# A change to a kernel

A Trainium2 kernel in raw Bass. Each change is traced through the code before it is run; then its result is given, and at the end why.

## The inputs

The reference program's inputs, by name, type and shape:

~~~text
x: float32 [6250, 128]
src: int32 [106250]
dst: int32 [106250]
edge_attr_64: float32 [106250, 64]
edge_weight: float32 [106250]
L0_gnn_W1: float32 [128, 192]
L0_gnn_b1: float32 [128]
L0_gnn_W2: float32 [128, 128]
L0_gnn_b2: float32 [128]
L0_gnn_Wih: float32 [384, 128]
L0_gnn_bih: float32 [384]
L0_gnn_Whh: float32 [384, 128]
L0_gnn_bhh: float32 [384]
L1_gnn_W: float32 [128, 128]
L1_gnn_bias: float32 [128]
L2_gnn_W: float32 [128, 128]
L2_gnn_b: float32 [128]
L2_gnn_prelu_w: float32 [1]
L3_gnn_W1: float32 [128, 256]
L3_gnn_b1: float32 [256]
L3_gnn_W2: float32 [256, 256]
L3_gnn_b2: float32 [256]
L3_gnn_W3: float32 [256, 128]
L3_gnn_b3: float32 [128]
~~~

## The kernel

This version passes the check below. Parts that the changes do not touch are left out, as marked.

~~~python
from contextlib import ExitStack
import concourse.bass as bass
from concourse import mybir
P = 128
N = 6250
E = 106250
FD = 128
ED = 64
HID = 256
NB = (N + P - 1) // P
NP = NB * P
TS = 16
# ... lines 13 to 15 left out
TH = 4
W = 64
HS = T // TH
RING = 8
PAD_NODE = N
CB = 7
CHUNKS = NB // CB
EPS = 1e-5
VT = 20
NK = (NB + 1) // 2
NV = 5
SUBS = -(-NK // 2)
HALF = 7
STAGES = 3
GB = 4
# ... lines 31 to 35 left out
PER_GROUP = 17
EARLY_BY, LATE_BY = 1, 18
# ... lines 38 to 73 left out
def build(nc, a, out):
    with ExitStack() as ctx:
        def sb(name, shape, dt=F32, c=ctx):
            return c.enter_context(nc.sbuf_tensor(name, shape, dt))
        def ps(name, shape, c):
            return c.enter_context(nc.psum_tensor(name, shape, F32))
# ... lines 80 to 89 left out
        tables = [nc.dram_tensor(f"x_table{i}", [NP, 3 * FD], BF16).ap() for i in range(2)]
        tables += [nc.dram_tensor("x_table2", [NP, FD], F32).ap()]
        h_table = nc.dram_tensor("h_table", [NP, HID], F32).ap()
        m_table = nc.dram_tensor("m_table", [NP, FD], F32).ap()
# ... lines 94 to 119 left out
        l3w2 = sb("l3w2", [P, 2, HID])
# ... lines 121 to 126 left out
        rows_a = sb("rows_a", [P, 3 * NP // 2])
# ... lines 128 to 149 left out
        def planes_of(rows):
            return rows[:, 0:3 * NP // 2].bitcast(BF16).rearrange("p (b q f) -> p q b f", q=3, b=NB)
        def triples_of(rows):
            return rows[:, 0:3 * NP // 2].bitcast(BF16).rearrange("p (b c) -> p b c", b=NB)
        with ExitStack() as c:
# ... lines 155 to 176 left out
            with nc.Block() as block:
                @block.sync
                def _(sp):
# ... lines 180 to 186 left out
                    for to, name in loads:
                        sp.dma_start(to[:], a[name]).then_inc(weights_in, 16)
# ... lines 189 to 242 left out
                def _(pe):
# ... lines 244 to 249 left out
                    mm.then_inc(rep_done, 1)
# ... lines 251 to 256 left out
        with ExitStack() as c:
# ... lines 258 to 262 left out
            with nc.Block() as block:
                @block.sync
                def _(sp):
# ... lines 266 to 272 left out
                    sp.wait_ge(left_zero, 16 * (2 * NP // (2 * P)))
                @block.tensor
                def _(pe):
                    pe.wait_ge(xt_in, 16)
                    for q, (j, n) in enumerate(PG):
# ... lines 278 to 282 left out
                        mm.then_inc(p_mul, 1)
# ... lines 284 to 290 left out
        with ExitStack() as c:
# ... lines 292 to 322 left out
            hot = sb("hot", [P, 4, TH, W], F32, c)
# ... lines 324 to 336 left out
            pa = ps("pa", [P, 512], c)
# ... lines 338 to 344 left out
            hot_ready, step_sum, added = sem("hot_ready"), sem("step_sum"), sem("added")
# ... lines 346 to 349 left out
            NARROW = LOWS[0]
# ... lines 351 to 379 left out
            with nc.Block() as block:
                @block.vector
                def _(dve):
# ... lines 383 to 474 left out
                    def message_sum(j):
                        if j >= 4:
                            dve.wait_ge(step_sum, j // 2 - 1)
                        V.tensor_tensor(hot[:, j % 4], per_block(iota_row[:, 0:W], TH),
                                        per_row(local0[:, j * TH:(j + 1) * TH], W), ALU.is_equal).then_inc(hot_ready, 1)
                        dve.wait_ge(gathered[j % RING], 16 * TH * (j // RING + 1))
                        dve.wait_ge(edge_mul, j + 1)
                        V.tensor_tensor(msg[:, j % 4], pm[:, j % 2], ring[:, j % RING], ALU.add).then_inc(pre_done, 1)
                    def add_sums(i):
                        ats = [dve.value_load(first_i[0:1, 2 * i + h:2 * i + h + 1], min_val=0, max_val=NP) for h in range(2)]
                        if i:
                            dve.wait_ge(added, i)
                        dve.wait_ge(step_sum, i + 1)
                        to = [acc[:, bass.ds(at, W)] for at in ats]
                        chain.step(V.tensor_tensor(to[0], to[0], pa[:, 0:W], ALU.add))
                        V.tensor_tensor(to[1], to[1], pa[:, W:2 * W], ALU.add).then_inc(added, 1)
# ... lines 491 to 519 left out
                    dve.wait_ge(added, HS // 2)
# ... lines 521 to 580 left out
                def _(pe):
                    def ranks(u):
# ... lines 583 to 585 left out
                        at = ps_sort[:, 0:VT * NK].rearrange("p (t k) -> p t k", k=NK)
                        nc.tensor.matmul(at, tri_b[:], in_pair[:, :, 0:NK], start=True, stop=False)
                        for t in range(VT - 1):
                            mm = nc.tensor.matmul(at[:, t + 1:VT, :], ones_b[:],
                                                  in_pair[:, t:t + 1, 0:NK].to_broadcast([P, VT - 1 - t, NK]),
                                                  start=False, stop=(t == VT - 2))
                        mm.then_inc(ranked, 1)
                    def sort(u):
                        pe.wait_ge(lots_ready, 2 * u + 2)
                        for t in range(VT):
                            mm = nc.tensor.matmul(ps_sort[:, 0:NV * (NK + 1)], at_rank[:, :, t],
                                                  spread[:, t].rearrange("p v k -> p (v k)"),
                                                  start=(t == 0), stop=(t == VT - 1))
                        mm.then_inc(sorted_, 1)
                    def blocks(n):
# ... lines 601 to 608 left out
                        for j, k in enumerate(sub_pairs(s)):
# ... lines 610 to 614 left out
                            rows = hot_d[:, h, j0 + j, :]
# ... lines 616 to 624 left out
                            mm = nc.tensor.matmul(ps_deg[:, 64 + 4 * u:68 + 4 * u], rows, slots[:, u % 2, 2:NV + 1, k],
                                                  start=False, stop=False)
                            if u >= NARROW:
                                mm.then_inc(filled, 1)
                        if u < NARROW:
                            mm.then_inc(filled, 1)
# ... lines 631 to 634 left out
                        for j, k in enumerate(sub_pairs(s)):
                            for q in range(2):
                                if 2 * k + q < NB:
                                    half = hot_s[:, h, j0 + j, q * P:(q + 1) * P]
                                    for v in range(3):
                                        mm = nc.tensor.matmul(ps_mat[:, f % 3, (2 * j + q) * P:(2 * j + q + 1) * P], half,
                                                              hot_w[:, h, v, j0 + j, :], start=(v == 0), stop=(v == 2))
                        mm.then_inc(filled, 1)
                    def edge_part(j):
# ... lines 644 to 647 left out
                        for t in range(TH):
                            mm = nc.tensor.matmul(pm[:, j % 2, t * FD:(t + 1) * FD],
                                                  edge[:, i % 2, (h * TH + t) * P:(h * TH + t + 1) * P], w1eT[:],
                                                  start=True, stop=True)
                        mm.then_inc(edge_mul, 1)
                    def sum_part(i):
                        pe.wait_ge(msg_done, 2 * i + 2)
                        pe.wait_ge(hot_ready, 2 * i + 2)
                        if i:
                            pe.wait_ge(added, i)
                        for h in range(2):
                            j = 2 * i + h
                            for t in range(TH):
                                mm = nc.tensor.matmul(pa[:, h * W:(h + 1) * W], msg[:, j % 4, t * FD:(t + 1) * FD],
                                                      hot[:, j % 4, t, :], start=(t == 0), stop=(t == TH - 1))
                        mm.then_inc(step_sum, 1)
# ... lines 664 to 690 left out
                def _(act):
                    for n in range(UN):
                        (u, s), q = divmod(n, SUBS), n % STAGES
                        w = sub_cols(s)
                        if n >= STAGES:
                            act.wait_ge(staged_out[q], 16 * sum(stores(i) for i in range(q, n, STAGES)))
# ... lines 697 to 706 left out
                        to = st_cnt[:, q, 1, 0:w] if u < NARROW else st_wt[:, q, 0:w]
                        nc.scalar.copy(to, ps_mat[:, f % 3, 0:w]).then_inc(evicted, 1)
# ... lines 709 to 714 left out
                def _(pool):
# ... lines 716 to 724 left out
                def _(sp):
# ... lines 726 to 743 left out
                    for q in range(STAGES):
                        sp.wait_ge(staged_out[q], 16 * sum(stores(i) for i in range(q, UN, STAGES)))
# ... lines 746 to 749 left out
            with ExitStack() as c2:
                rec_t = sb("rec_t", [P, 8], F32, c2)
                near = sb("near", [P, 3], F32, c2)
# ... lines 753 to 770 left out
                with nc.Block() as block:
                    @block.sync
                    def _(sp):
# ... lines 774 to 780 left out
                    def _(pool):
# ... lines 782 to 791 left out
                    def _(pe):
# ... lines 793 to 797 left out
                        def a_tile(v, t):
# ... lines 799 to 805 left out
                            nc.tensor.matmul(pa[:, 0:P], row1[:], hot2[:, 1, :], start=False, stop=False).then_inc(rest_used, 1)
# ... lines 807 to 812 left out
                    def _(act):
# ... lines 814 to 816 left out
                    def _(dve):
# ... lines 818 to 820 left out
                        def a_tile(v, t):
                            taken_by(dve, rest_in, 16)
                            dve.sem_inc(rest_go, 1)
                            V.tensor_tensor(near[:], rec_t[:, 2:5], iota_blk[:, bass.ds(v, 1)].to_broadcast([P, 3]),
                                            ALU.subtract).then_inc(rest_near, 1)
# ... lines 826 to 834 left out
                        def at_end(v):
# ... lines 836 to 838 left out
                            to = acc[:, bass.ds(v * P, P)]
                            V.tensor_tensor(to, to, pa[:, 0:P], ALU.add).then_inc(rest_near, 1)
# ... lines 841 to 866 left out
        with ExitStack() as c:
# ... lines 868 to 871 left out
            small = sb("small_gru", [P, 4, CB], F32, c)
# ... lines 873 to 880 left out
            with nc.Block() as block:
                @block.tensor
                def _(pe):
                    for n in range(NB):
# ... lines 885 to 892 left out
                        for cols, terms in (
# ... lines 894 to 896 left out
                            for q, (node_part, wt) in enumerate(terms):
                                mm = nc.tensor.matmul(o[:, cols], node_part, wt, start=(q == 0),
                                                      stop=(q == len(terms) - 1))
                        mm.then_inc(conv_done, 1)
                @block.scalar
                def _(act):
                    for ch in range(CHUNKS):
                        at = 4 * ch
                        act.wait_ge(act_in, at + 1)
                        nc.scalar.activation(t1[:, :, 0:2 * FD], t1[:, :, 0:2 * FD], ACT.Sigmoid).then_inc(act_out, 1)
                        act.wait_ge(act_in, at + 2)
                        nc.scalar.activation(t1[:, :, 2 * FD:3 * FD], t1[:, :, 2 * FD:3 * FD], ACT.Tanh).then_inc(act_out, 1)
                        act.wait_ge(act_in, at + 3)
                        nc.scalar.activation(t1[:, :, 0:FD], y2[:, ch % 2], ACT.Square).then_inc(act_out, 1)
                        act.wait_ge(act_in, at + 4)
                        nc.scalar.activation(small[:, 2, :], small[:, 1, :], ACT.Sqrt).then_inc(act_out, 1)
                @block.sync
                def _(sp):
# ... lines 915 to 917 left out
                    for ch in range(CHUNKS + 2):
# ... lines 919 to 923 left out
                        if ch >= 2:
                            js = slice((ch - 2) * CB, (ch - 1) * CB)
# ... lines 926 to 933 left out
                def _(dve):
# ... lines 935 to 940 left out
                    for ch in range(CHUNKS):
                        js = slice(ch * CB, (ch + 1) * CB)
                        xc = x[:, js, :]
                        y = y2[:, ch % 2]
                        at = 4 * ch
# ... lines 946 to 958 left out
                        dve.wait_ge(act_out, at + 1)
                        chain.step(V.tensor_tensor(h_n, h_n, gate_r, ALU.mult))
                        V.tensor_tensor(i_n, i_n, h_n, ALU.add).then_inc(act_in, 1)
                        dve.wait_ge(act_out, at + 2)
# ... lines 963 to 969 left out
                        V.tensor_tensor(y, y, per_row(s_sum, FD), ALU.subtract).then_inc(act_in, 1)
                        dve.wait_ge(act_out, at + 3)
                        chain.step(V.tensor_reduce(s_var, t1[:, :, 0:FD], AX.X, ALU.add))
                        V.tensor_scalar(s_var, s_var, 1.0 / FD, EPS, ALU.mult, ALU.add).then_inc(act_in, 1)
                        dve.wait_ge(act_out, at + 4)
# ... lines 975 to 979 left out
                        chain.step(V.tensor_tensor(rest, y, planes[:, 0, js, :], ALU.subtract))
                        chain.step(V.tensor_copy(planes[:, 1, js, :], rest))
                        chain.step(V.tensor_tensor(rest, rest, planes[:, 1, js, :], ALU.subtract))
                        V.tensor_copy(planes[:, 2, js, :], rest).then_inc(rows_ready, 1)
                        dve.wait_ge(rows_ready, ch + 1)
        clear_sems()
        edge_ctx.close()
        rows_b = sb("rows_b", [P, 2 * NP])
# ... lines 988 to 994 stand in the diff
            stats = [given] if exact else [given[:, q] for q in range(3)]
            MDT = F32 if exact else BF16
            two = kind == "hidden2"
            wide = K * P
# ... lines 999 to 1004 stand in the diff
                each = dense / (len(low_groups) + 1)
                mixed = []
# ... lines 1007 to 1010 left out
            has_fwd = [g * GB >= low_n for g in products]
# ... lines 1012 to 1014 left out
            beside = [[] for _ in weights]
            so_far = 0
            for n, w in enumerate(weights):
                so_far += w
                done = sum(len(js) for js in beside)
                beside[n] = [j for j in range(done, min(low_js, so_far * low_js // usable))]
            assert sum(len(js) for js in beside) == low_js
            span = LAP if lows == 1 else low_n * P
            begun = [((p + 1) * CHKS + FIRST, g) for p, g in enumerate(products)]
            fwd_before = [sum(has_fwd[:p]) * CHKS + (ch if has_fwd[p] else 0) for p in range(len(products)) for ch in range(CHKS)]
# ... lines 1025 to 1035 stand in the diff
            tasks, starts = [g for _, g in begun], [n for n, _ in begun]
            TASKS = len(tasks)
            ENDS = starts[-1] + 5
            if lows == 1:
                for g, n in zip(tasks, starts):
# ... lines 1041 to 1049 stand in the diff
                rev = sb(f"rev_{name}", [P, REVS, CHK, GB * P], BF16, c) if both else None
                once = 1 if exact else 2
                sums = sb(f"sums_{name}", [P, once, K, GB * P], F32, c)
                lefts = 1 if two else 2
                left = sb(f"left_{name}", [P, lefts, K, GB * P], F32, c)
                diag = sb(f"diag_{name}", [P, 2, GB, P], F32, c)
                own = None if exact else sb(f"own_{name}", [P, 2, GB, P], F32, c)
                ys = 1 if kind in ("hidden", "hidden2") else 2
                y2 = sb(f"y_{name}", [P, ys, GB, Fo], F32, c)
                t1 = None if kind in ("hidden", "hidden2") else sb(f"t1_{name}", [P, GB, Fo], F32, c)
# ... lines 1060 to 1071 stand in the diff
                sums_room = sums_room[:, wide:]
                if not exact:
                    sums_room = sums_room.bitcast(BF16)
                hot2 = sums_room[:, 0:kinds * P].rearrange("p (q c) -> p q c", q=kinds)
                row2 = sums_room[:, kinds * P:kinds * (P + row_n)].rearrange("p (q c) -> p q c", q=kinds)
                po = ps(f"po_{name}", [P, 2, K, 512], c)
                pcs = 1 if exact and kind != "last" else 2
# ... lines 1079 to 1085 stand in the diff
                self_ready, taken = sem(f"self_ready_{name}"), sem(f"taken_{name}")
                left_in = [sem(f"left_in_{name}{q}") for q in range(2)]
                conv_done, conv_read = sem(f"conv_done_{name}"), sem(f"conv_read_{name}")
# ... lines 1089 to 1093 left out
                gathered = [sem(f"gathered_{name}{q}") for q in range(RL)]
                hot_ready, step_sum, added = sem(f"hot_ready_{name}"), sem(f"step_sum_{name}"), sem(f"added_{name}")
# ... lines 1096 to 1103 left out
                mid_ready, planes_ready = sem(f"mid_ready_{name}"), sem(f"planes_ready_{name}")
                near_at = 4 if both else 5 + lows
                EARLY = 2 if exact else CHKS + 1
                assert exact or sum(len(js) for js in beside[:EARLY - 1]) <= RL
                def blocks_in(g):
                    return min(GB, NB - g * GB)
                def nodes_of(g):
# ... lines 1111 to 1116 stand in the diff
                    return rounds, tiles
                def at_task(n):
                    return [(f, n - at) for f, at in enumerate(starts) if 0 <= n - at < 5]
                def steps_at(n):
                    return beside[n] if n < len(beside) else []
                with nc.Block() as block:
                    @block.sync
                    def _(sp):
# ... lines 1125 to 1146 left out
                    def _(pool):
                        def rest():
                            rounds, tiles = rest_counts(pool)
                            def a_round(v):
                                def a_tile(t):
                                    taken_by(pool, rest_go, 1)
                                    pool.sem_inc(passed, 1)
                                    for q in range(kinds):
                                        at = kinds - 1 - q
                                        pool.indirect_dma_start(
                                            row2[:, q, :], None, table,
                                            bass.IndirectOffsetOnAxis(rec_t[:, at:at + 1].bitcast(U32), 0)
# ... lines 1159 to 1162 left out
                            reg_loop(pool, rounds, a_round)
                        def rows_of_step(j):
                            if j >= RL:
# ... lines 1166 to 1172 stand in the diff
                        for j in range(ahead):
                            rows_of_step(j)
                        rest()
                        for j in range(ahead, low_js):
                            rows_of_step(j)
                    @block.tensor
                    def _(pe):
                        free_at_first(pe, rest_used)
                        def rest():
                            rounds, tiles = rest_counts(pe)
                            def a_round(v):
                                def a_tile(t):
                                    taken_by(pe, rest_got, 1)
                                    taken_by(pe, rest_hot, kinds)
                                    for q in range(kinds):
                                        for k in range(row_n // P):
                                            o = k if exact else 0
                                            mm = nc.tensor.matmul(pl[:, o * P:(o + 1) * P], row2[:, q, k * P:(k + 1) * P],
                                                                  hot2[:, q, :], start=False, stop=False)
                                    mm.then_inc(rest_used, 1)
# ... lines 1193 to 1195 left out
                                nc.tensor.matmul(pl[:, 0:wide], zero[:, 0:P], zero[:, 0:wide], start=False,
# ... lines 1197 to 1199 left out
                        def half_step(j):
                            pe.wait_ge(hot_ready, j + 1)
                            if exact:
# ... lines 1203 to 1215 stand in the diff
                            p, ch = divmod(n, CHKS)
                            g = products[p]
                            steps = steps_at(n)
# ... lines 1219 to 1227 left out
                            if ch == 0 and p >= 2:
                                pe.wait_ge(taken, sum(at < n for at in starts))
                            for j in range(CHK):
# ... lines 1231 to 1235 left out
                                for k in range(K):
                                    for q, rows in enumerate(stats):
                                        mm = nc.tensor.matmul(
# ... lines 1239 to 1241 left out
                                if j == CHK - 1:
                                    mm.then_inc(chunk_used, 1)
# ... lines 1244 to 1246 left out
                        def own_part(f, b, alone):
# ... lines 1248 to 1252 left out
                            for k in range(K):
                                for d in range(nb):
                                    rows = given[:, g * GB + d, k * P:(k + 1) * P] if exact else own[:, f % 2, d, :]
                                    mm = nc.tensor.matmul(po[:, b, k, d * P:(d + 1) * P], rows, diag[:, f % 2, d, :],
                                                          start=alone, stop=(alone or d == nb - 1))
                            mm.then_inc(summed, 1)
                        def conv(f):
# ... lines 1260 to 1264 left out
                            for d in range(blocks_in(tasks[f])):
                                o = pc[:, f % pcs, d * Fo:(d + 1) * Fo]
                                if kind == "last":
                                    mm = nc.tensor.transpose(o, sums[:, f % once, 0, d * P:(d + 1) * P], ident[:])
                                else:
                                    for k in range(K):
                                        mm = nc.tensor.matmul(o, sums[:, f % once, k, d * P:(d + 1) * P], wts[k],
                                                              start=(k == 0), stop=(k == K - 1))
                            mm.then_inc(conv_done, 1)
                        def turn(f):
                            pe.wait_ge(y_ready, f + 1)
                            for k in range(2):
                                for d in range(blocks_in(tasks[f])):
                                    mm = nc.tensor.transpose(pc[:, 0, (k * GB + d) * P:(k * GB + d + 1) * P],
                                                             y2[:, f % ys, d, k * P:(k + 1) * P], ident[:])
                            mm.then_inc(turned, 1)
                        def widths(f):
# ... lines 1282 to 1284 left out
                            for d in range(blocks_in(tasks[f])):
                                for k in range(2):
                                    mm = nc.tensor.matmul(pw[:, d * P:(d + 1) * P], y_t[:, k, d * P:(d + 1) * P],
                                                          l3w3[:, k, :], start=(k == 0), stop=(k == 1))
                            mm.then_inc(wide_done, 1)
# ... lines 1290 to 1308 left out
                    def _(act):
                        rounds, tiles = rest_counts(act)
                        free_at_first(act, rest_free)
                        def a_round(v):
# ... lines 1313 to 1318 left out
                            act.dma_start(left_sum[:, 0:K, bass.ds(v * P, P)], rest_s).then_inc(rest_out, 16)
# ... lines 1320 to 1322 left out
                        def load_left(f):
                            g = tasks[f]
                            nb = blocks_in(g)
                            if f >= lefts:
                                act.wait_ge(taken, f - lefts + 1)
                            act.dma_start(left[:, f % lefts, :, 0:nb * P], left_sum[:, 0:K, g * GB * P:(g * GB + nb) * P]
# ... lines 1329 to 1343 stand in the diff
                            act.wait_ge(rows_ready, f + 1)
                            if kind == "last":
                                if nb * P + g * GB * P <= N:
                                    act.dma_start(out[g * GB * P:(g * GB + nb) * P, :].rearrange("(b p) f -> p b f", p=P),
                                                  x[:, js, :]).then_inc(rows_out[f % 2], 16)
                                else:
                                    act.dma_start(out[g * GB * P:N, :], x[0:N - g * GB * P, g * GB, :]
# ... lines 1351 to 1359 left out
                        for n in range(ENDS):
# ... lines 1361 to 1365 left out
                            for f, piece in at_task(n):
# ... lines 1367 to 1379 left out
                                if kind in ("relu", "prelu", "last") and piece == 3:
                                    act.wait_ge(act_in, 2 * f + 2)
                                    nc.scalar.activation(small[:, 2, 0:nb], small[:, 1, 0:nb], ACT.Sqrt).then_inc(act_out, 1)
                                if piece == 4:
                                    store(f)
                        act.wait_ge(rows_out[0], 16 * ((TASKS + 1) // 2))
                        act.wait_ge(rows_out[1], 16 * (TASKS // 2))
                    @block.vector
# ... lines 1388 to 1393 stand in the diff
                            def a_round(v):
                                def a_tile(t):
                                    taken_by(dve, rest_in, 16)
                                    dve.sem_inc(rest_go, 1)
                                    V.tensor_tensor(near[:, 0:kinds], rec_t[:, near_at:near_at + kinds],
                                                    iota_blk[:, bass.ds(v, 1)].to_broadcast([P, kinds]),
                                                    ALU.subtract).then_inc(rest_near, 1)
# ... lines 1401 to 1408 left out
                                V.tensor_copy(rest_s, pl[:, 0:wide].rearrange("p (k c) -> p k c", c=P)).then_inc(rest_near, 1)
# ... lines 1410 to 1413 left out
                        def low_hots(j):
                            ts = slice(j * TH, (j + 1) * TH)
                            if j >= HL:
                                dve.wait_ge(step_sum, j - HL + 1)
                            V.tensor_tensor(hot[:, j % HL], per_block(iota_row[:, 0:W], TH), per_row(low_loc[:, ts], W),
                                            ALU.is_equal).then_inc(hot_ready, 1)
# ... lines 1420 to 1440 stand in the diff
                            if f >= 2:
                                dve.wait_ge(summed, f - 1)
                            mark = V.tensor_tensor(diag[:, f % 2, 0:nb, :], per_block(ident[:], nb),
                                                   per_row(self_n[:, js], P), ALU.mult)
                            if not exact:
                                mark = V.tensor_tensor(own[:, f % 2, 0:nb, :], x[:, js, :], per_row(dis_in[:, js], FD), ALU.mult)
                            mark.then_inc(self_ready, 1)
                        def add_rev(n):
# ... lines 1449 to 1452 left out
                            to = mat[:, m % slots, 0:nb]
                            V.tensor_tensor(to, to, rev[:, n % REVS, :, 0:nb * P].rearrange("p s (d c) -> p d s c", c=P),
                                            ALU.add).then_inc(chunk_ready, 1)
# ... lines 1456 to 1474 stand in the diff
                                    end += W
                                chain.step(V.memset(acc[:, :, at:end], 0.0))
                        def finish(f):
                            nb, js = blocks_in(tasks[f]), nodes_of(tasks[f])
                            xc = x[:, js, :]
# ... lines 1480 to 1483 left out
                            V.tensor_tensor(y, pc[:, f % pcs, 0:nb * Fo].rearrange("p (b f) -> p b f", f=Fo),
                                            per_row(dis_in[:, js], Fo), ALU.mult).then_inc(conv_read, 1)
                            dve.wait_ge(conv_read, f + 1)
                            chain.step(V.tensor_tensor(y, y, per_block(bias, nb), ALU.add))
                            if kind == "hidden":
                                chain.step(V.tensor_scalar(y, y, 0.0, None, ALU.max))
                                V.tensor_tensor(made[:, js, :], y, per_row(dis_out[:, js], Fo), ALU.mult).then_inc(rows_ready, 1)
# ... lines 1491 to 1504 left out
                            V.tensor_tensor(y, y, per_row(s_sum, FD), ALU.subtract).then_inc(act_in, 1)
                        def finish_norm(f):
                            nb, js = blocks_in(tasks[f]), nodes_of(tasks[f])
# ... lines 1508 to 1519 left out
                            if kind == "prelu":
                                V.tensor_tensor(made[:, js, :], xc, per_row(dis_out[:, js], FD), ALU.mult).then_inc(rows_ready, 1)
# ... lines 1522 to 1525 left out
                            chain.step(V.tensor_copy(made[:, 1, js, :], t))
                            chain.step(V.tensor_tensor(t, t, made[:, 1, js, :], ALU.subtract))
                            V.tensor_copy(made[:, 2, js, :], t).then_inc(rows_ready, 1)
                            dve.wait_ge(rows_ready, f + 1)
                        def finish_wide(f):
                            nb, js = blocks_in(tasks[f]), nodes_of(tasks[f])
                            dve.wait_ge(wide_done, f + 1)
# ... lines 1533 to 1539 stand in the diff
                            add_rev(1)
                        own_rows(0)
                        for n in range(ENDS):
                            if n == EARLY - 1:
                                rest()
                                if exact:
# ... lines 1546 to 1550 left out
                                    take(f, (p - 1) % 2)
                                    if f + 1 < TASKS:
                                        own_rows(f + 1)
# ... lines 1554 to 1564 stand in the diff
                                if piece == FINISH:
                                    finish(f)
                                if two and piece == 2:
                                    finish_wide(f)
# ... lines 1569 to 1587 stand in the diff
    from concourse.bass_utils import run_bass_kernel_spmd
    i = {k: np.asarray(v) for k, v in inputs.items()}
    def padded(v, n, fill):
# ... lines 1591 to 1632 left out
~~~

## The check

Each version is built for the chip and then run in the instruction-level simulator with its race detector on. The run must end, and the outputs must be finite and agree with the reference within bounds. A version can fail by a data race, a semaphore race, a deadlock, NaN or inf, wrong values, a read of memory that it has not written, or a refusal by the build. The simulator fills memory that was never written with NaN and refuses most reads of bytes that still belong to an earlier tile. The race detector takes semaphore waits and drains, with what follows from them, as order. Queue order serves between TensorE's matmuls and transposes, except in the row-tile case below; on another engine it does not order a compute instruction's write after an earlier compute instruction's read, whatever the distance. It also counts as data races, when nothing orders them, two engines on one PSUM bank and 32-partition quadrant, reads included; two matmuls from different row tiles of one tiling mode into one bank and quadrant; and two Pool instructions in which different Q7 cores both read or both write the same 16 partitions, the cores being counted from each operand's start partition. A wait on an engine's compute instruction covers its earlier compute instructions. Most reads of SBUF or PSUM bytes last written under another tensor's name are refused, padding included.

## Change 1, to the kernel above

~~~diff
--- before.py
+++ after.py
@@ -988,7 +988,7 @@
         def rows_of(rows, width):
             return rows[:, 0:NB * width].rearrange("p (b f) -> p b f", f=width)
         def layer(name, kind, K, Fo, given, mats, self_n, dis_in, bias, dis_out, wts, table, table_out, made, stored, slots,
-                  lows, spare):
+                  lows, ring_rooms, split_rooms):
             both = len(mats) == 2
             exact = kind not in ("relu", "prelu")
             weighted = exact
@@ -999,6 +999,11 @@
             RDT, row_n = (F32, wide) if exact else (BF16, 3 * P)
             low_n, low_js, low_loc, low_at = LOWS[lows], low_steps[lows], low_local[lows], low_first[lows]
             low_groups = list(range(low_n // GB))
+            BANKS, SUMS, LAG = (1, 4, 1) if two else (3, 2, 3)
+            def in_full(j):
+                return min(low_js, -(-j // SUMS) * SUMS)
+            def needed(g):
+                return in_full(PER_GROUP * g + LATE_BY)
             products = [GROUPS - 1] + list(range(low_n // GB, GROUPS - 1))
             dense = len(products)
             if both:
@@ -1025,11 +1030,11 @@
             fwd_chunks = [n for n in range(len(products) * CHKS) if has_fwd[n // CHKS]]
             if both:
                 for n, g in begun:
-                    assert g * GB >= low_n or sum(len(js) for js in beside[:n]) >= min(low_js, PER_GROUP * g + LATE_BY)
+                    assert g * GB >= low_n or sum(len(js) for js in beside[:n]) >= needed(g)
             if not both:
                 free = [p * CHKS + at for p in range(1, len(products) + 1) for at in LATER]
                 for q in low_groups:
-                    at = next(n for n in free if sum(len(js) for js in beside[:n]) >= min(low_js, PER_GROUP * q + LATE_BY))
+                    at = next(n for n in free if sum(len(js) for js in beside[:n]) >= needed(q))
                     free = [n for n in free if n > at]
                     begun.append((at, q))
             begun.sort()
@@ -1041,9 +1046,9 @@
                     if g * GB < low_n:
                         assert sum(len(js) for js in beside[:n]) < PER_GROUP * (g + LAP // (GB * P)) - EARLY_BY
             FINISH = 1 if kind in ("hidden", "hidden2") else 2
-            RL = 3 if two else 4
-            HL = 2 if two else 4
-            pas = 1 if two else 3
+            RL = len(ring_rooms)
+            HL, HOTS_AHEAD = (3, 1) if two else (8, 3)
+            SPLITS = 2 if two else 2 + len(split_rooms)
             with ExitStack() as c:
                 mat = sb(f"mat_{name}", [P, slots, GB, CHK, P], MDT, c)
                 REVS = 3
@@ -1060,12 +1065,12 @@
                 small = sb(f"small_{name}", [P, 4, GB], F32, c)
                 y_t = sb(f"yt_{name}", [P, 2, GB * P], F32, c) if two else None
                 acc = sb(f"acc_{name}", [P, K, span + W], F32, c)
-                room = spare[:, 0:RL * TH * wide] if exact else spare[:, 0:RL * TH * row_n // 2].bitcast(BF16)
-                ring = room.rearrange("p (q t f) -> p q t f", q=RL, t=TH)
+                ring = [(room if exact else room.bitcast(BF16)).rearrange("p (t f) -> p t f", t=TH) for room in ring_rooms]
                 hot = sb(f"hot_{name}", [P, HL, TH, W], BF16, c)
-                split = sb(f"split_{name}", [P, 2, 3, TH, wide], BF16, c) if exact else None
+                split = [sb(f"split{q}_{name}", [P, 3, TH, wide], BF16, c)[:] for q in range(2)] if exact else []
+                split += [room.bitcast(BF16).rearrange("p (v t f) -> p v t f", v=3, t=TH) for room in split_rooms]
                 rec_t = sb(f"rec_{name}", [P, 8], F32, c)
-                near = sb(f"near_{name}", [P, 2], F32, c)
+                near = small[:, 0, 0:2]
                 kinds = 2 if both else 1
                 sums_room = sums[:].rearrange("p q k c -> p (q k c)")
                 rest_s = sums_room[:, 0:wide].rearrange("p (k c) -> p k c", c=P)
@@ -1079,7 +1084,7 @@
                 pc = ps(f"pc_{name}", [P, pcs, Fo * GB], c)
                 pw = ps(f"pw_{name}", [P, 512], c) if two else None
                 pl = ps(f"pl_{name}", [P, 512], c)
-                pa = pl[:].unsqueeze(1) if two else ps(f"pa_{name}", [P, pas, 512], c)
+                pa = pl[:].unsqueeze(1) if two else ps(f"pa_{name}", [P, BANKS, 512], c)
                 mat_in = [sem(f"mat_in_{name}{q}") for q in range(slots)]
                 rev_in = [sem(f"rev_in_{name}{q}") for q in range(REVS)]
                 summed, chunk_ready, chunk_used = sem(f"summed_{name}"), sem(f"chunk_ready_{name}"), sem(f"chunk_used_{name}")
@@ -1111,6 +1116,8 @@
                     return slice(g * GB, g * GB + blocks_in(g))
                 def is_low(g):
                     return g * GB < low_n
+                def sum_room(j):
+                    return pa[:, j // SUMS % BANKS, j % SUMS * K * W:(j % SUMS + 1) * K * W]
                 def rest_counts(eng):
                     rounds = eng.value_load(left_i[0:1, 0:1], min_val=1, max_val=NB)
                     tiles = eng.value_load(left_i[0:1, 2:3], min_val=1, max_val=T)
@@ -1166,7 +1173,7 @@
                                 wait_apart(pool, planes_ready if exact else step_sum, j - RL + 1, passed)
                             for t in range(TH):
                                 pool.indirect_dma_start(
-                                    ring[:, j % RL, t, :], None, table,
+                                    ring[j % RL][:, t, :], None, table,
                                     bass.IndirectOffsetOnAxis(low_src[:, j * TH + t:j * TH + t + 1].bitcast(U32), 0)
                                 ).then_inc(gathered[j % RL], 16)
                         ahead = 0 if exact else RL
@@ -1203,13 +1210,14 @@
                                 pe.wait_ge(planes_ready, j + 1)
                             else:
                                 pe.wait_ge(gathered[j % RL], 16 * TH * (j // RL + 1))
-                            if j >= pas:
-                                pe.wait_ge(added, j - pas + 1)
+                            if j % SUMS == 0 and j >= BANKS * SUMS:
+                                pe.wait_ge(added, j - BANKS * SUMS + SUMS)
+                            to = sum_room(j)
                             for k in range(K):
                                 for t in range(TH):
                                     for v in range(3):
-                                        rows = split[:, j % 2, v, t, k * P:(k + 1) * P] if exact else ring[:, j % RL, t, v * P:(v + 1) * P]
-                                        mm = nc.tensor.matmul(pa[:, j % pas, k * W:(k + 1) * W], rows, hot[:, j % HL, t, :],
+                                        rows = split[j % SPLITS][:, v, t, k * P:(k + 1) * P] if exact else ring[j % RL][:, t, v * P:(v + 1) * P]
+                                        mm = nc.tensor.matmul(to[:, k * W:(k + 1) * W], rows, hot[:, j % HL, t, :],
                                                               start=(t == 0 and v == 0), stop=(t == TH - 1 and v == 2))
                             mm.then_inc(step_sum, 1)
                         def chunk(n):
@@ -1329,15 +1337,15 @@
                                           ).then_inc(left_in[f % 2], 16)
                         def high(j):
                             act.wait_ge(gathered[j % RL], 16 * TH * (j // RL + 1))
-                            if j >= 2:
-                                act.wait_ge(step_sum, j - 1)
+                            if j >= SPLITS:
+                                act.wait_ge(step_sum, j - SPLITS + 1)
                             for t in range(TH):
-                                part = nc.scalar.activation(split[:, j % 2, 0, t, :], ring[:, j % RL, t, :], ACT.Copy,
+                                part = nc.scalar.activation(split[j % SPLITS][:, 0, t, :], ring[j % RL][:, t, :], ACT.Copy,
                                                             scale=low_weight[:, j * TH + t:j * TH + t + 1])
                             part.then_inc(high_ready, 1)
                         def mid(j):
                             act.wait_ge(high_off, j + 1)
-                            nc.scalar.copy(split[:, j % 2, 1], ring[:, j % RL]).then_inc(mid_ready, 1)
+                            nc.scalar.copy(split[j % SPLITS][:, 1], ring[j % RL]).then_inc(mid_ready, 1)
                         def store(f):
                             g = tasks[f]
                             nb, js = blocks_in(g), nodes_of(g)
@@ -1388,6 +1396,7 @@
                     def _(dve):
                         chain = Chain(dve, d_dve)
                         V = nc.vector
+                        begun_adds = [0]
                         def rest():
                             rounds, tiles = rest_counts(dve)
                             free_at_first(dve, rest_read)
@@ -1420,21 +1429,25 @@
                         def off_high(j):
                             dve.wait_ge(high_ready, j + 1)
                             for t in range(TH):
-                                row = ring[:, j % RL, t, :]
+                                row = ring[j % RL][:, t, :]
                                 part = V.scalar_tensor_tensor(out=row, in0=row, scalar=low_weight[:, j * TH + t:j * TH + t + 1],
-                                                              in1=split[:, j % 2, 0, t, :], op0=ALU.mult, op1=ALU.subtract)
+                                                              in1=split[j % SPLITS][:, 0, t, :], op0=ALU.mult, op1=ALU.subtract)
                             part.then_inc(high_off, 1)
                         def last_plane(j):
                             dve.wait_ge(mid_ready, j + 1)
-                            V.tensor_tensor(split[:, j % 2, 2], ring[:, j % RL], split[:, j % 2, 1],
+                            V.tensor_tensor(split[j % SPLITS][:, 2], ring[j % RL], split[j % SPLITS][:, 1],
                                             ALU.subtract).then_inc(planes_ready, 1)
+                        def add_until(end):
+                            while begun_adds[0] < end and in_full(begun_adds[0] + 1) <= end:
+                                add_sums(begun_adds[0])
+                                begun_adds[0] += 1
                         def add_sums(j):
                             at = dve.value_load(low_at[0:1, j:j + 1], min_val=0, max_val=span)
                             if j:
                                 dve.wait_ge(added, j)
-                            dve.wait_ge(step_sum, j + 1)
+                            dve.wait_ge(step_sum, in_full(j + 1))
                             to = acc[:, :, bass.ds(at, W)]
-                            V.tensor_tensor(to, to, pa[:, j % pas, 0:K * W].rearrange("p (k c) -> p k c", c=W),
+                            V.tensor_tensor(to, to, sum_room(j).rearrange("p (k c) -> p k c", c=W),
                                             ALU.add).then_inc(added, 1)
                         def own_rows(f):
                             nb, js = blocks_in(tasks[f]), nodes_of(tasks[f])
@@ -1456,19 +1469,21 @@
                         def take(f, b):
                             g = tasks[f]
                             nb = blocks_in(g)
+                            if is_low(g):
+                                add_until(needed(g))
                             dve.wait_ge(summed, f + 1)
                             dve.wait_ge(left_in[f % 2], 16 * (f // 2 + 1))
                             s = sums[:, f % once, :, 0:nb * P]
                             mark = V.tensor_tensor(s, po[:, b, :, 0:nb * P], left[:, f % lefts, :, 0:nb * P], ALU.add)
                             if is_low(g):
                                 chain.step(mark)
-                                dve.wait_ge(added, min(low_js, PER_GROUP * g + LATE_BY))
+                                dve.wait_ge(added, needed(g))
                                 at = g * GB * P % span
                                 mark = V.tensor_tensor(s, s, acc[:, :, at:at + nb * P], ALU.add)
                             mark.then_inc(taken, 1)
                             if is_low(g) and lows == 1 and (g + 1) * GB < low_n:
                                 dve.wait_ge(taken, f + 1)
-                                dve.wait_ge(added, sum(len(js) for js in beside[:starts[f]]))
+                                dve.wait_ge(added, begun_adds[0])
                                 end = at + nb * P
                                 if end == span:
                                     chain.step(V.tensor_tensor(acc[:, :, 0:W], acc[:, :, 0:W], acc[:, :, span:], ALU.add))
@@ -1533,7 +1548,7 @@
                             V.tensor_tensor(made[:, js, :], pw[:, 0:nb * P].rearrange("p (b f) -> p b f", f=FD),
                                             per_row(dis_out[:, js], FD), ALU.mult).then_inc(rows_ready, 1)
                         chain.step(V.memset(acc[:], 0.0))
-                        for j in range(HL - 1):
+                        for j in range(HOTS_AHEAD):
                             low_hots(j)
                         if both:
                             add_rev(0)
@@ -1554,11 +1569,11 @@
                             if both and n + 2 in fwd_chunks:
                                 add_rev(n + 2)
                             for j in steps_at(n):
-                                if j + HL - 1 < low_js:
-                                    low_hots(j + HL - 1)
+                                if j + HOTS_AHEAD < low_js:
+                                    low_hots(j + HOTS_AHEAD)
                                 if exact and j + 1 < low_js:
                                     off_high(j + 1)
-                                add_sums(j)
+                                add_until(j + 1 - LAG)
                                 if exact and j + 1 < low_js:
                                     last_plane(j + 1)
                             for f, piece in at_task(n):
@@ -1569,19 +1584,23 @@
                                 if piece == 3 and kind in ("relu", "prelu", "last"):
                                     finish_norm(f)
             clear_sems()
-        def spare_of(rows, used):
-            return rows[:, used:used + 3 * NP // 2 - NP]
-        spare_a, spare_b = spare_of(rows_a, NP), spare_of(rows_b, 3 * NP // 2)
+        def rooms_of(rows, at, end, size):
+            return [rows[:, q:q + size] for q in range(at, end - size + 1, size)]
+        step_planes, step_rows = TH * 3 * P // 2, TH * P
+        a_end, b_end = 3 * NP // 2, 2 * NP
         layer("l1", "relu", 1, FD, planes_of(rows_a), (counts_fwd, counts_rev), self1, dis1, l1b, dis2, [l1w[:]],
-              tables[0], tables[1], planes_of(rows_b), triples_of(rows_b), 3, 0, spare_b)
+              tables[0], tables[1], planes_of(rows_b), triples_of(rows_b), 3, 0, rooms_of(rows_b, a_end, b_end, step_planes), [])
         layer("l2", "prelu", 1, FD, planes_of(rows_b), (counts_fwd,), self2, dis2, l2b, dis3, [l2w[:]],
-              tables[1], tables[2], rows_of(rows_a, FD), rows_of(rows_a, FD), 3, 0, spare_b)
+              tables[1], tables[2], rows_of(rows_a, FD), rows_of(rows_a, FD), 6, 0,
+              rooms_of(rows_b, a_end, b_end, step_planes) + rooms_of(rows_a, NP, a_end, step_planes), [])
         layer("l3a", "hidden", 1, HID, rows_of(rows_a, FD), (weights_fwd,), self3, dis3, l3b1, dis3, [l3w1[:]],
-              tables[2], h_table, rows_of(rows_b, HID), rows_of(rows_b, HID), 3, 0, spare_a)
+              tables[2], h_table, rows_of(rows_b, HID), rows_of(rows_b, HID), 3, 0, rooms_of(rows_a, NP, a_end, step_rows), [])
         layer("l3b", "hidden2", 2, HID, rows_of(rows_b, HID), (weights_fwd,), self3, dis3, l3b2, dis3,
-              [l3w2[:, 0, :], l3w2[:, 1, :]], h_table, m_table, rows_of(rows_a, FD), rows_of(rows_a, FD), 2, 1, spare_a)
+              [l3w2[:, 0, :], l3w2[:, 1, :]], h_table, m_table, rows_of(rows_a, FD), rows_of(rows_a, FD), 2, 1,
+              rooms_of(rows_a, NP, a_end, 2 * step_rows), [])
         layer("l3c", "last", 1, FD, rows_of(rows_a, FD), (weights_fwd,), self3, dis3, l3b3, None, None,
-              m_table, None, None, None, 3, 0, spare_a)
+              m_table, None, None, None, 3, 0, rooms_of(rows_a, NP, a_end, step_rows),
+              rooms_of(rows_b, 0, 3 * step_planes, step_planes))
 def kernel(**inputs):
     import numpy as np
     import concourse.bacc as bacc
~~~

### Trace

1. The hunks in order.
- `layer` takes `ring_rooms, split_rooms` in place of `spare`.
- New `BANKS, SUMS, LAG`: (1, 4, 1) for `two`, else (3, 2, 3). New helpers `in_full` and `needed`.
- The build-time assert and the `next(...)` search use `needed`.
- `RL = len(ring_rooms)`, `HL, HOTS_AHEAD` = (3, 1) or (8, 3), `SPLITS`.
- `ring` and `split` become lists of views. `near` becomes `small[:, 0, 0:2]`.
- `pa` has `BANKS` banks, and `sum_room(j)` packs `SUMS` steps into one bank.
- The Pool gather writes `ring[j % RL]`.
- `half_step` has a new `added` wait and writes `sum_room(j)`.
- ScalarE `high` and `mid`, and VectorE `off_high` and `last_plane`, index by `SPLITS`.
- New `begun_adds` and `add_until`. `add_sums` waits `step_sum >= in_full(j + 1)`.
- `take` calls `add_until(needed(g))` and changes its `added` waits.
- The hot prologue and the step loop use `HOTS_AHEAD` and `LAG`.
- The layer calls get rooms in `rows_a` and `rows_b`. l2 goes from 3 to 6 `mat` slots.

2. Room sizes. NB = 49, NP = 6272, a_end = 9408, b_end = 12544, step_planes = 768, step_rows = 512.
- l1: 3136 // 768 gives RL = 4.
- l2: 4 + 4 gives RL = 8.
- l3a and l3c: RL = 6.
- l3b: size 1024 gives RL = 3.
- l3c: three split rooms, SPLITS = 5.

A 768-word room is 1536 bf16, which is 4 × 384 for a ring and 3 × 4 × 128 for a split. `gathered` is built over `range(RL)`. The shapes agree.

3. Do the new rooms overlap live data? In l2, `made` is `rows_a[:, 0:6272]` and the rooms start at 6272. The l1 planes there are dead after l1's block. In l3c, `rows_b[:, 0:2304]` held l3b's input, and l3c's `given` is `rows_a`. Each room is written (gather, `high`, `mid`, `last_plane`) under the same tensor name before it is read. No overlap arises.

4. PSUM for l3b: BANKS = 1, SUMS = 4, K·W = 128, so four rooms fill the 512 columns of `pl`. TensorE writes steps 0 to 3. `add_until(j + 1 - 1)` at j = 1, 2, 3 finds `in_full(1) = 4 > end` and emits nothing. At j = 4 (end = 4) it emits adds 0 to 3, each behind `step_sum >= 4`. TensorE step 4 waits `added >= 4 - 4 + 4 = 4`, and step 8 waits 8. Reads and writes of the bank alternate. Each `start=True` group closes before the next opens, so clearing the written-bits harms no open sum.

5. Can l3b deadlock? In VectorE iteration j = 4 the order is `low_hots(5)`, `off_high(5)`, adds 0 to 3, `last_plane(5)`.
- `low_hots(5)` waits `step_sum >= 3`, which steps 0 to 2 supply.
- `off_high(5)` waits `high_ready >= 6`. `high(5)` waits `step_sum >= 5 - 2 + 1 = 4` (step 3, free of `added`). Its gather needs `planes_ready >= 3`, already met.
- TensorE step 4 then runs once the adds are done.

In iteration 5, `off_high(6)` needs `step_sum >= 5`, which step 4 gives. `low_hots(6)` needs 4. No cycle appears among the steps. The ScalarE order of `high` and `mid` is left out.

6. PSUM for the other layers: step j uses bank `j // 2 % 3`. Step 6 waits `added >= 2`, and step 8 waits 4. At VectorE iteration 4, end = 2 emits adds 0 and 1 behind `step_sum >= 2`, reading bank 0. TensorE can then be at steps 2 to 5, in banks 1 and 2. Iteration 6 emits adds 2 and 3 (bank 1) while TensorE is in bank 2 or 0. For its `added` wait, step 6 needs only iteration 4. `low_hots(j + 3)` with HL = 8 waits `step_sum >= j - 4`, and in l3a `off_high(j + 1)` needs `step_sum >= j`. At j = 4 this is step 3, which has no `added` wait. At j = 6 it is step 5, also free. At j = 7 it is step 6, whose adds were emitted at j = 4. All of these waits are met.

7. The tail. With LAG, the loop's last call has end = `low_js - LAG`, so the final adds depend on `take`. For the last low group, `needed(g) = min(low_js, ...)` plausibly equals `low_js`. The old wait `min(low_js, 17g + 18)` had to cover all steps of that group, so it reached `low_js`. `add_until(low_js)` passes `in_full(b + 1) <= low_js` always. The waits on `step_sum` in `take` are met, because the start n satisfies `sum(beside[:n]) >= needed(g)` and those steps precede chunk n on TensorE. The TensorE loop order is left out.

8. Build-time conditions. `needed` rounds up by at most 1 (or 3 for l3b). For l1 the assert could fail on a tight schedule, and `next` could run dry elsewhere. The `lows == 1` assert bounds the starts from above. `weights`, `LOWS`, `LAP` and `LATER` are left out, so these counts cannot be formed.

9. The lap reset (`lows == 1`). After `take`, the wait is `added >= begun_adds[0]`, the count of adds emitted so far, so the fold and `memset` follow all of them. Later adds wait `added >= j`, and `chain.step` sits behind the `memset`. Adds now come later than before, never beyond `sum(beside[:n])`, so none lands early in a lapped region. Adds from `needed(g)` upward start at `17g + 18` or later, past group g by the meaning of LATE_BY. The values hold.

10. `near` aliasing `small[:, 0, 0:2]`. `rest()` runs at `n == EARLY - 1` and writes `near` on VectorE. `finish` uses `small`, probably `s_sum` in row 0, in lines left out. The first start is `CHKS + FIRST`. For non-exact layers `rest` runs at n = CHKS, and `finish` runs at start + 2, later. For exact layers `rest` runs at n = 1. The question is a later `small` write against the reads of `near` in `rest`. Those reads feed `hot2`, whose increments TensorE consumes (`taken_by(pe, rest_hot, kinds)`). `finish` lies behind `conv_done` and `summed` from later TensorE work, which carries that order. Name and dtype match. ScalarE touches rows 1 and 2 only.

11. Split reuse. `high(j)` waits `step_sum >= j - SPLITS + 1`, the last reader of that slot. `mid` follows `high_off`, and `last_plane` follows `mid_ready`. For l3c, j = 5 waits 1 for slot 0. Ring reuse keeps `j - RL + 1`. Both are closed.

12. Space. PSUM bank counts are unchanged. `hot` grows by 2 KiB, or 512 B in l3b. l2's `mat` doubles, but l2 has no `rev`. CHK is left out, so the total cannot be formed. Moving the 8-byte `near` suggests l3b was fitted tightly. The `mat_in` waits are indexed by `slots`.

13. Weighing. No printed line yields a certain fault. The riskiest new access is the VectorE read of the shared bank in l3b. It is closed by `dve.wait_ge(step_sum, in_full(j + 1))` and `pe.wait_ge(added, j - BANKS * SUMS + SUMS)`. The open risks are SBUF space, the build asserts, and unseen ordering around `near`. The forecast is a pass.

Verdict before the run: it passes the check (chance of passing: 66 in 100).

### Result

The version passed the check. It also gave the right result on a Trainium2 chip.

## Why change 1 passed

A near version failed with a data race:

~~~text
PsumBankConflict: PSUM bank conflict (core 0): DVE READ(pa_l1) and the earlier PE WRITE(pa_l1) both use PSUM bank 5, partitions 0-31, and nothing orders them: the earlier instruction is PE instruction #15518 and engine DVE is only synchronized with PE instructions through #15494.
Prior Instruction I-39920 :  PE Matmult out=[dt.float32@pa_l1_set+64:[[1536, 128], [1, 64]]] in=[dt.bfloat16@hot_l1_set+960:[[2048, 128], [1, 64]], dt.bfloat16@rows_b_set+24832:[[25088, 128], [1, 128]]] start_tensor_calc=False stop_tensor_calc=True tile_size=(128, 128) tile_position=(0, 0)  update:S[step_sum_l1]++1
[cut]
~~~

From that version to this one (the hunks that bear on the fault; 4 others are left out):

~~~diff
--- before.py
+++ after.py
@@ -1000,4 +1000,9 @@
             low_n, low_js, low_loc, low_at = LOWS[lows], low_steps[lows], low_local[lows], low_first[lows]
             low_groups = list(range(low_n // GB))
+            BANKS, SUMS, LAG = (1, 4, 1) if two else (3, 2, 3)
+            def in_full(j):
+                return min(low_js, -(-j // SUMS) * SUMS)
+            def needed(g):
+                return in_full(PER_GROUP * g + LATE_BY)
             products = [GROUPS - 1] + list(range(low_n // GB, GROUPS - 1))
             dense = len(products)
@@ -1045,5 +1050,4 @@
             HL, HOTS_AHEAD = (3, 1) if two else (8, 3)
             SPLITS = 2 if two else 2 + len(split_rooms)
-            PAS, LAG = (4, 2) if two else (9, 3)
             with ExitStack() as c:
                 mat = sb(f"mat_{name}", [P, slots, GB, CHK, P], MDT, c)
@@ -1115,6 +1118,5 @@
                     return g * GB < low_n
                 def sum_room(j):
-                    r = j % PAS
-                    return pa[:, r % banks, (r // banks) * K * W:(r // banks + 1) * K * W]
+                    return pa[:, j // SUMS % BANKS, j % SUMS * K * W:(j % SUMS + 1) * K * W]
                 def rest_counts(eng):
                     rounds = eng.value_load(left_i[0:1, 0:1], min_val=1, max_val=NB)
@@ -1209,6 +1211,6 @@
                             else:
                                 pe.wait_ge(gathered[j % RL], 16 * TH * (j // RL + 1))
-                            if j >= PAS:
-                                pe.wait_ge(added, j - PAS + 1)
+                            if j % SUMS == 0 and j >= BANKS * SUMS:
+                                pe.wait_ge(added, j - BANKS * SUMS + SUMS)
                             to = sum_room(j)
                             for k in range(K):
@@ -1437,5 +1439,5 @@
                                             ALU.subtract).then_inc(planes_ready, 1)
                         def add_until(end):
-                            while begun_adds[0] < end:
+                            while begun_adds[0] < end and in_full(begun_adds[0] + 1) <= end:
                                 add_sums(begun_adds[0])
                                 begun_adds[0] += 1
@@ -1444,5 +1446,5 @@
                             if j:
                                 dve.wait_ge(added, j)
-                            dve.wait_ge(step_sum, j + 1)
+                            dve.wait_ge(step_sum, in_full(j + 1))
                             to = acc[:, :, bass.ds(at, W)]
                             V.tensor_tensor(to, to, sum_room(j).rearrange("p (k c) -> p k c", c=W),
~~~

The weakest place was the packing of several step sums into one PSUM bank. The Trainium skill's "PSUM — Partial Sum Buffer" states that two engines on one bank and quadrant collide even at different addresses, so the guard must go by bank.

This version puts `SUMS` consecutive steps in one bank (`j // SUMS % BANKS`). `dve.wait_ge(step_sum, in_full(j + 1))` holds each read until the bank's last step is done. `pe.wait_ge(added, j - BANKS * SUMS + SUMS)` holds its reuse until all its rooms are read. In l1, steps 0 and 1 share bank 0, their adds wait for `step_sum` 2, and step 6 waits for `added` 2.

The near version guarded by room. With `PAS = 9` and `r % banks` over three banks (the message gives `pa_l1` a row of 1536 = 3 × 512), steps j and j + 3 share a bank. TensorE step j + 3 waited only for `added >= j - 5`, and add j only for `step_sum >= j + 1`.

The message shows a VectorE read of `pa_l1` against a `step_sum_l1` matmul at offset +64, the second room, in bank 5. That matmul, #15518, lies 24 past #15494. The pair is likely add j and step j + 3; the message does not name them. In the kernel before the change, l1 kept one sum per bank, so `added >= j - pas + 1` guarded the whole bank.

The trace in hindsight. Steps 4 and 6 decided it. They ran the bank rotation against the two waits that the near version lacked.

Step 5 says "`low_hots(5)` waits `step_sum >= 3`, which steps 0 to 2 supply"; 5 − 3 + 1 = 3 holds. 

Steps 5, 7, 8, 9, 10 and 12 rested on left-out lines. Step 7's "plausibly equals `low_js`" and step 10's `s_sum` in row 0 were guesses.

The pass settles the build asserts, the SBUF space, the tail of adds and the ordering around `near`. The separate chip run gave the right result.

To carry over. When a change packs several matmul outputs into one PSUM bank, check both waits per bank rather than per room. Where those outputs share a quadrant and TensorE does not wait for the reader between them, the reader must wait for the bank's last matmul, and the next writer must wait for every earlier read of that bank.
